# A change to a kernel

A Trainium2 kernel in raw Bass. Each change is traced through the code before it is run; then its result is given, and at the end why.

## The inputs

From the reference program:

~~~python
kernel_name = 'mk_gnn_preln_d4_gnn_r8_636a00'
~~~

The reference program's inputs, by name, type and shape:

~~~text
x: float32 [6250, 128]
src: int32 [106250]
dst: int32 [106250]
edge_attr3_4x1: float32 [106250, 4, 1]
edge_type_64: int32 [106250]
edge_weight1: float32 [106250, 1]
L0_gnn_W_self0: float32 [128, 128]
L0_gnn_W_neigh0: float32 [128, 128]
L0_gnn_b0: float32 [128]
L0_gnn_W_self1: float32 [128, 128]
L0_gnn_W_neigh1: float32 [128, 128]
L0_gnn_b1: float32 [128]
L0_gnn_W_self2: float32 [128, 128]
L0_gnn_W_neigh2: float32 [128, 128]
L0_gnn_b2: float32 [128]
L1_gnn_coeffs_t: float32 [3]
L1_gnn_lin_weight: float32 [3, 128, 128]
L1_gnn_lin_bias: float32 [3, 128]
L1_gnn_att_src: float32 [3, 1, 4, 32]
L1_gnn_att_dst: float32 [3, 1, 4, 32]
L3_gnn_weight: float32 [16, 128, 128]
L3_gnn_w_comp: float32 [64, 16]
L3_gnn_h_bias: float32 [128]
L3_gnn_loop_weight: float32 [128, 128]
~~~

## The kernel

This version passes the check below. Parts that the changes do not touch are left out, as marked.

~~~python
from contextlib import ExitStack
import concourse.bass as bass
from concourse import mybir
F32 = mybir.dt.float32
BF16 = mybir.dt.bfloat16
I32 = mybir.dt.int32
ALU = mybir.AluOpType
ACT = mybir.ActivationFunctionType
AX = mybir.AxisListType.X
P = 128
NODES = 6250
FEAT = 128
HEADS = 4
HC = FEAT // HEADS
EDGES = 106250
RELS = 64
BASES = 16
COEFS = 3
BLOCKS = -(-NODES // P)
LAST = NODES - (BLOCKS - 1) * P
ROWS = BLOCKS * P
EP = P
EC = -(-EDGES // EP)
CT = 10
CU = 6
CHUNKS = -(-EC // (CT * CU)) * CU
CI = CHUNKS // CU
CB = CT * BLOCKS
EW = CHUNKS * CT
SU = 10
SI = -(-EC // SU)
SPARE = EP * EC - EDGES
LIVE = EC - SPARE
PART_RUNS = [(0, 112), (112, P - 1)]
UNROLL = 16
HALF = UNROLL // 2
MAX_TILES = (EDGES + BLOCKS * P) // P
TILES = -(-MAX_TILES // UNROLL) * UNROLL
ITERS = TILES // UNROLL
RING = 4
W = 8
AUX = FEAT + HEADS
GB = 7
GI = BLOCKS // GB
BIG = float(2.0 ** 100)
TINY = float(2.0 ** -126)
LN_EPS = 1e-5
SLOPE = 0.2
assert 0 <= SPARE < EC and CI * CU * CT == EW and EC <= EW and GB * GI == BLOCKS
assert TILES % 8 == 0 and TILES // 8 <= P and CB <= 512
SUMS = ["sage0 F", "sage1 F", "sage2 F", "gat F",
        "rk0 F", "rk0 R", "rk1 F", "rk1 R", "rk2 F", "rk2 R", "rk3 F", "rk3 R", "rel F"]
SCALED = SUMS[3:]
ROWS_NAMED = ["sage0 F", "rk0 F", "rk0 R", "rel F"]
QUAD = 4
QUADS = TILES // QUAD
QRING = 4
WINDOW = 8
WINDOWS = TILES // WINDOW
SLOTS = 9
SLOT_BANKS = 3
PAD_BLOCKS = 44
assert TILES % PAD_BLOCKS == 0 and PAD_BLOCKS < BLOCKS
SUM_WORDS = (BLOCKS + SLOTS - 1) * AUX
WHOLE = [(0, BLOCKS)]
SEVENTHS = [(n * GB, (n + 1) * GB) for n in range(GI)]
THIRDS = [(0, 17), (17, 33), (33, BLOCKS)]
TABLES = {"sage0": WHOLE, "sage1": SEVENTHS, "sage2": SEVENTHS, "gat": SEVENTHS, "peak": WHOLE,
          "rk0": WHOLE, "rk1": THIRDS, "rk2": THIRDS, "rk3": THIRDS}
PAUSES = {"sage0 F": 5, "sage1 F": 4, "sage2 F": 14, "peak F": SI - 23}
def gnn_kernel(nc, x, src, dst, edge_attr, edge_type, edge_weight, W_self0, W_neigh0, b0, W_self1,
               W_neigh1, b1, W_self2, W_neigh2, b2, coeffs, lin_weight, lin_bias, att_src, att_dst,
               rel_weight, w_comp, h_bias, loop_weight, out):
    with ExitStack() as ctx:
        def sb(name, shape, dt=F32):
            return ctx.enter_context(nc.sbuf_tensor(name, shape, dt))
        def sem(name):
            return ctx.enter_context(nc.semaphore(name))
        def dram(name, shape, dt=F32):
            return nc.dram_tensor(name, shape, dt, kind="Internal").ap()
# ... lines 81 to 89 left out
        X = sb("X", [P, BLOCKS, FEAT])
        H = sb("H", [P, BLOCKS, FEAT])
        work = sb("work", [P, 2 * SUM_WORDS])
        K = work[:, 0:BLOCKS * FEAT].rearrange("p (b f) -> p b f", f=FEAT)
        sums_flat = {"R": work[:, 0:SUM_WORDS], "F": work[:, SUM_WORDS:]}
        SUM_OF = {key: flat.rearrange("p (b f) -> p b f", f=AUX)[:, 0:BLOCKS, :] for key, flat in sums_flat.items()}
        ACC, ACC_R = SUM_OF["F"], SUM_OF["R"]
        lists = {"F": sb("list_F", [P, TILES, W]), "R": sb("list_R", [P, TILES, W])}
        rows_of_list = {"F": sb("rows_F", [P, TILES], I32), "R": sb("rows_R", [P, TILES], I32)}
        slot_of = {"F": sb("slot_F", [1, TILES], I32), "R": sb("slot_R", [1, TILES], I32)}
        rows = sb("rows", [P, UNROLL, AUX])
        onehot = sb("onehot", [P, UNROLL, P])
        iota_i = sb("iota_i", [P, P], I32)
        part_i = sb("part_i", [P, 1], I32)
        iota = sb("iota", [P, P])
# ... lines 105 to 119 left out
        PEAK = sb("PEAK", [P, BLOCKS, HEADS])
        ADM = sb("ADM", [P, BLOCKS, 2 * HEADS])
        REC = sb("REC", [P, BLOCKS, HEADS])
# ... lines 123 to 139 left out
        PARTS = 3
        NV = PARTS * 2 * HEADS
        groups_bf = hflat[:, 0:2 * RING * P].bitcast(BF16)
        onehot4 = groups_bf[:, 0:2 * RING * P].rearrange("p (s t e) -> p s t e", s=2, t=RING)
        member4 = groups_bf[:, 2 * RING * P:].rearrange("p (s t e) -> p s t e", s=2, t=RING)
        at = 2 * RING * P
        ADM_PARTS = hflat[:, at:at + BLOCKS * NV // 2].bitcast(BF16).rearrange("p (b k h) -> p b k h", b=BLOCKS, k=PARTS)
# ... lines 147 to 152 left out
        W_REL = work[:, 0:RELS * FEAT]
        W_MIX = work[:, 2048:2048 + RELS * FEAT]
        K_LAST = work[:, 8704:8704 + BLOCKS * FEAT].rearrange("p (b f) -> p b f", f=FEAT)
        SQ = 4 * 512
        stage = lists["R"][:, :, :].rearrange("p t w -> p (t w)")[:, 0:3 * SQ].rearrange("p (s n) -> p s n", s=3)
        bases_sb = work[0:BASES, 2048 + RELS * FEAT:2048 + RELS * FEAT + 4096].rearrange("b (i o) -> b i o", o=32)
        def place(at, n, dt=F32, p=EP):
            v = work[0:p, at:at + n]
            return v if dt == F32 else v.bitcast(dt)
# ... lines 162 to 171 left out
        earlier, ones, zeros = (work[:, at:at + n // 2].bitcast(BF16) for at, n in ((EW * 15, P), (EW * 15 + 64, P), (EW * 15 + 128, 512)))
# ... lines 173 to 175 left out
        member_bf = work[0:EP, 850:850 + CU * CB // 2].bitcast(BF16).rearrange("p (s n) -> p s n", s=CU)
        rank_t = work[0:EP, 2330:2330 + CB]
        carry = work[:, 2830:2830 + BLOCKS]
        small = work[:, 2880:2880 + 5 * BLOCKS].rearrange("p (k b) -> p k b", k=5)
        small_i = work[:, 3150:3150 + BLOCKS].bitcast(I32)
        tile_no_i = work[:, 11060:11068].bitcast(I32)
        tile_no = work[:, 11068:11076]
        tile_blk = work[:, 11076:11084]
        tile_blk_i = work[:, 11084:11092].bitcast(I32)
        tile_slot = work[:, 11092:11100]
        tile_bank = work[:, 11500:11516].rearrange("p (k j) -> p k j", k=2)
        tile_slot_i = work[:, 11516:11524].bitcast(I32)
        tile_cmp = work[:, 11100:11100 + 8 * BLOCKS].rearrange("p (t b) -> p t b", b=BLOCKS)
        ps = ctx.enter_context(nc.psum_tensor("ps", [P, 8, 512], F32))
        half_of = [ps[:, SLOT_BANKS * n:SLOT_BANKS * (n + 1), :] for n in range(2)]
        raw_blank = sem("raw_blank")
        spare_ready = sem("spare_ready")
        raw_loaded = sem("raw_loaded")
        weights_loaded = sem("weights_loaded")
        x_loaded = sem("x_loaded")
        iotas = sem("iotas")
        consts = sem("consts")
        pads_ready = sem("pads_ready")
        pads_written = sem("pads_written")
# ... lines 200 to 230 left out
        share_members = sem("share_members")
        rows_turned = sem("rows_turned")
# ... lines 233 to 260 left out
        def quads_before(name):
            return QUADS * SUMS.index(name)
        def windows_before(name):
            return WINDOWS * SUMS.index(name)
        def quad_of_rows(q):
            return rows[:, q % QRING * QUAD:(q % QRING + 1) * QUAD, :].rearrange("p t f -> p (t f)")
        def quad_there(name, q):
            return 16 * (1 if name == "gat F" else QUAD) * (q // QRING + 1)
        def table_at(eng, name):
            eng.wait_ge(table_written, 16 * parts_through(name))
        def parts_through(name):
            names = list(TABLES)
            return sum(len(TABLES[other]) for other in names[:names.index(name) + 1])
        def blocks_of_tiles(engine, t):
            _, values = nc.values_load_multi_w_load_instructions(
                block_of[0:1, t:t + UNROLL], engines=(engine,), min_val=0, max_val=BLOCKS - 1,
                skip_runtime_bounds_check_because="each is a count of BLOCKS - 1 comparisons")
            return values
        def blocks_of_body(engine, i):
            _, values = nc.values_load_multi_w_load_instructions(
                block_of[0:1, bass.ds(i * UNROLL, UNROLL)], engines=(engine,), min_val=0, max_val=BLOCKS - 1,
                skip_runtime_bounds_check_because="each is a count of BLOCKS - 1 comparisons")
            return values
        def firsts_of(engine, key, w, n):
            _, values = nc.values_load_multi_w_load_instructions(
                slot_of[key][0:1, w * WINDOW:(w + n) * WINDOW].rearrange("o (w j) -> o w j", j=WINDOW)[:, :, 0], engines=(engine,),
                min_val=0, max_val=(BLOCKS - 1) * AUX,
                skip_runtime_bounds_check_because="each is AUX times a count of BLOCKS - 1 comparisons")
            return values
        def slots_of(engine, key, w):
            _, values = nc.values_load_multi_w_load_instructions(
                slot_of[key][0:1, w * WINDOW + 1:(w + 1) * WINDOW], engines=(engine,),
                min_val=0, max_val=2 * 512 + AUX,
                skip_runtime_bounds_check_because="each block has a tile, so that eight tiles in a row are of eight blocks in a row at most")
            return values
        block = ctx.enter_context(nc.Block())
        @block.sync
        def _(sp):
# ... lines 299 to 311 left out
            for k, key in enumerate("FR"):
                sp.wait_ge(blocks_ready, k + 1)
                sp.dma_start(slot_dram[key].rearrange("(p j) -> p j", j=8), tile_slot_i[0:TILES // 8, :]).then_inc(blocks_written, 16)
                if key == "F":
                    sp.dma_start(block_dram.rearrange("(p j) -> p j", j=8), tile_blk_i[0:TILES // 8, :]).then_inc(blocks_written, 16)
                sp.wait_ge(blocks_written, 32 if key == "F" else 48)
                sp.dma_start(slot_of[key][:, :], slot_dram[key].rearrange("(o t) -> o t", o=1)).then_inc(blocks_loaded, 16)
            def load_list(k, key):
                for q in range(SU):
                    sp.wait_ge(scattered[q], 16 * len(range(q, EC, SU)) * (k + 1))
                sp.dma_start(lists[key][:, :, :].rearrange("p t w -> p (t w)"),
                             list_dram[key][0:P * TILES, :].rearrange("(p t) w -> p (t w)", p=P)).then_inc(list_loaded, 16)
            n = 0
            for name, parts in TABLES.items():
# ... lines 326 to 337 left out
                if name == "peak":
# ... lines 339 to 342 left out
                    for q in range(QUADS):
                        if q < QRING:
                            sp.wait_ge(spilled[q], 16 * (QUADS // QRING))
                        else:
                            sp.wait_ge(quad_summed, quads_before("gat F") + q - QRING + 1)
                        sp.dma_start(quad_of_rows(q), gat_rows[q]).then_inc(quad_landed["gat F"][q % QRING], 16)
                if name == "sage0":
                    for q in range(4):
# ... lines 351 to 379 left out
        def _(pool):
            nc.gpsimd.iota(iota_i[:, :], pattern=[[1, P]], base=0, channel_multiplier=0).then_inc(iotas, 1)
            nc.gpsimd.iota(part_i[:, :], pattern=[[0, 1]], base=0, channel_multiplier=1).then_inc(iotas, 1)
            nc.gpsimd.iota(tile_no_i, pattern=[[1, 8]], base=0, channel_multiplier=8).then_inc(iotas, 1)
            nc.gpsimd.iota(rows_of_list["F"][:, :], pattern=[[0, TILES // PAD_BLOCKS], [P, PAD_BLOCKS]], base=0, channel_multiplier=1).then_inc(iotas, 1)
            nc.gpsimd.iota(spare_i, pattern=[[1, SPARE]], base=LIVE, channel_multiplier=EC).then_inc(iotas, 1)
            def scatter(key, c):
                pool.indirect_dma_start(out=list_dram[key], out_offset=bass.IndirectOffsetOnAxis(ap=to_row[key][:, c:c + 1], axis=0),
                                        in_=lists[key][0:EP, c, :], in_offset=None).then_inc(scattered[c % SU], 16)
            pool.wait_ge(pads_written, 32)
            for c in range(EC):
                if c % (CU * CT) == 0:
                    pool.wait_ge(records_ready, c // (CU * CT) + 1)
                if c == LIVE:
                    pool.wait_ge(spare_ready, 1)
                scatter("F", c)
            def gathers(name, from_table):
                key, n0 = name[-1], quads_before(name)
                for q in range(QUADS):
                    if n0 + q >= QRING:
                        pool.wait_ge(quad_summed, n0 + q - QRING + 1)
                    for s in range(QUAD):
                        t = q * QUAD + s
                        pool.indirect_dma_start(out=rows[:, t % UNROLL, 0:FEAT], out_offset=None, in_=from_table,
                                                in_offset=bass.IndirectOffsetOnAxis(ap=rows_of_list[key][:, t:t + 1], axis=0)
                                                ).then_inc(quad_landed[name][q % QRING], 16)
            def peak_gathers():
                for q in range(QUADS):
                    if q >= QRING:
                        pool.wait_ge(spilled[q % QRING], 16 * (q // QRING))
                        pool.wait_ge(alphas_moved, q - QRING + 1)
                    for s in range(QUAD):
                        t = q * QUAD + s
                        pool.indirect_dma_start(out=rows[:, t % UNROLL, :], out_offset=None, in_=gat_table,
                                                in_offset=bass.IndirectOffsetOnAxis(ap=rows_of_list["F"][:, t:t + 1], axis=0)
                                                ).then_inc(peak_landed[q % QRING], 16)
# ... lines 416 to 438 left out
        def _(act):
# ... lines 440 to 450 left out
            def store_window(key, w, m0, firsts):
                act.wait_ge(window_summed, m0 + w + 1)
                nc.scalar.copy(sums_flat[key][:, bass.ds(firsts[w % 10], SLOTS * AUX)].rearrange("p (k f) -> p k f", k=SLOT_BANKS),
                               half_of[w % 2][:, :, 0:SLOTS * AUX // SLOT_BANKS]).then_inc(window_stored, 1)
            def store_windows(name):
                key, m0 = name[-1], windows_before(name)
                for w in range(WINDOWS):
                    if w % 10 == 0:
                        firsts = firsts_of(mybir.EngineType.Activation, key, w, 10)
                    store_window(key, w, m0, firsts)
            def root_of(k):
                act.wait_ge(variance, k + 1)
                nc.scalar.sqrt(stat[:, 2, :], stat[:, 1, :]).then_inc(root, 1)
            def peak_pass():
                for q in range(QUADS):
                    act.wait_ge(alphas_moved, q + 1)
                    if q >= 2:
                        act.wait_ge(peak_summed, q - 1)
                    for t in range(q * QUAD, (q + 1) * QUAD):
                        for h in range(HEADS - 1):
                            ins = nc.scalar.mul(diag[:, t % (2 * QUAD), h, :], ident[:, :], share[:, t, h:h + 1])
                        ins.then_inc(diag_ready, 1)
            def share_and_sums():
                m0 = windows_before("gat F")
                for i in range(ITERS + 2):
                    for g in range(UNROLL // RING):
                        if i < ITERS:
                            act.wait_ge(rows_turned, i * (UNROLL // RING) + g + 3)
                            nc.scalar.copy(member4[:, g % 2, :, :].rearrange("p t e -> p (t e)"), ps[:, 7, :]).then_inc(turned_copied, 1)
                        if g == 0 and 1 <= i <= ITERS:
                            act.wait_ge(shares_raw, i)
# ... lines 482 to 487 left out
            def copy_turned(k):
                c = GI * k
                for g in range(GI):
                    act.wait_ge(dense_turned, c + g + 1)
                    if g >= 2:
                        act.wait_ge(dense_out, c + g - 1)
                    for n in range(2 if k < 3 else 1):
                        ins = nc.scalar.copy(turned[g % 2][n][:, :, :].rearrange("p g f -> p (g f)"),
                                             ps[:, 2 * n:2 * n + 2, :].rearrange("p k f -> p (k f)")[:, 0:GB * P])
                    ins.then_inc(dense_copied, 1)
# ... lines 498 to 512 left out
            for g in range(GI):
                act.wait_ge(dense_turned, GI * 4 + g + 1)
                nc.scalar.copy(H[:, g * GB:(g + 1) * GB, :].rearrange("p g f -> p (g f)"),
                               ps[:, g % 4 * 2:g % 4 * 2 + 2, :].rearrange("p k f -> p (k f)")[:, 0:GB * P]).then_inc(dense_copied, 1)
            store_windows("rel F")
        class Steps:
            def __init__(self, dve):
                self.dve, self.n, self.reg, self.per = dve, 0, None, 0
            def __call__(self, ins, wait=True):
                self.n += 1
                ins.then_inc(step, 1)
                if wait:
                    self.dve.wait_ge(step, self.n if self.reg is None else self.reg * self.per + (self.n - self.skipped))
            def enter(self, reg, per, start=0):
                self.reg, self.per, self.n0, self.skipped = reg, per, self.n, per * start
            def leave(self, trips):
                assert self.n - self.n0 == self.per, (self.n - self.n0, self.per)
                self.n = self.n0 + self.per * trips
                self.reg = None
        @block.vector
        def _(dve):
            v = nc.vector
            def move(into, of):
                return v.tensor_scalar(into, of, 1.0, None, ALU.mult)
            st = Steps(dve)
            dve.sem_inc(chunk_ranked, 2)
            dve.sem_inc(fetch_read, 1)
            for view, n, at in ((src_i, 1, ROWS), (dst_i, 1, ROWS), (type_i, 1, 0), (norm_f, 1, 0.0), (attr_f, HEADS, 0.0)):
                v.memset(view[:, LIVE * n:], at).then_inc(raw_blank, 1)
            dve.wait_ge(iotas, 5)
            st(v.tensor_copy(iota[:, :], iota_i[:, :]), False)
            st(v.tensor_copy(iota_bf[:, :], iota_i[:, :]), False)
            st(v.tensor_copy(part[:, :], part_i[:, :]), False)
            st(v.tensor_copy(tile_no, tile_no_i))
            v.tensor_scalar(ident[:, :], iota[:, :], part[:, 0:1], None, ALU.is_equal).then_inc(consts, 1)
            v.tensor_scalar(earlier[:, :], iota[:, :], part[:, 0:1], None, ALU.is_gt).then_inc(consts, 1)
            v.memset(ones[:, :], 1.0).then_inc(consts, 1)
            v.memset(zeros[:, :], 0.0).then_inc(consts, 1)
            v.memset(naught[:, :], 0.0).then_inc(consts, 1)
            st(v.tensor_scalar(valid[:, :], part[:, :], float(LAST), None, ALU.is_lt), False)
            st(v.memset(X[:, BLOCKS - 1, :], 0.0), False)
            for key in "FR":
                st(v.memset(lists[key][:, :, :], 0.0))
                st(v.tensor_copy(lists[key][:, :, 0], rows_of_list["F"][:, :]), False)
                if key == "F":
                    st(v.tensor_scalar(lists[key][:, :, 1], rows_of_list["F"][:, :], float(RELS), None, ALU.mult), False)
# ... lines 559 to 563 left out
            def blocks_of_nodes(key, near):
                st(v.tensor_scalar(key_t, near, 7, None, ALU.arith_shift_right))
                st(v.tensor_copy(hi_f[key], key_t))
            def records():
                st(v.tensor_tensor(self_f, src_i, dst_i, ALU.is_equal))
                for key, near, far in (("F", dst_i, src_i), ("R", src_i, dst_i)):
# ... lines 570 to 576 left out
                    st(v.tensor_tensor(rec[:, :, 0], pos_all, far, ALU.add))
                    st(v.tensor_copy(rec[:, :, 3:3 + HEADS], attr_f.rearrange("p (c h) -> p c h", h=HEADS)))
                rec = lists["F"][0:EP, 0:EW, :]
                st(v.scalar_tensor_tensor(out=rec[:, :, 1], in0=src_i, scalar=float(RELS), in1=type_i, op0=ALU.mult, op1=ALU.add))
                st(v.tensor_copy(rec[:, :, 7], norm_f))
            def members(key, i, t, m0):
                dve.wait_ge(chunk_summed, i * CU + (m0 + t + 1))
                hi = hi_f[key][:, bass.ds(i * CU * CT + t * CT, CT)].unsqueeze(2).to_broadcast([EP, CT, BLOCKS])
                v.tensor_tensor(member_bf[:, t, :].rearrange("p (c b) -> p c b", b=BLOCKS), hi,
                                iota[0:EP, 0:BLOCKS].unsqueeze(1).to_broadcast([EP, CT, BLOCKS]),
                                ALU.is_equal).then_inc(chunk_members, 1)
            blocks_of_nodes("F", dst_i)
            for k, key in enumerate("FR"):
                m0 = 2 * k * CHUNKS
                with dve.Fori(0, CI) as i:
                    for t in range(CU):
                        members(key, i, t, m0)
                if k == 0:
                    dve.wait_ge(pads_written, 32)
                    records()
                dve.wait_ge(counts_closed, k + 1)
                st(v.tensor_reduce(small[:, 0, :], ps[:, 6, 0:CB].rearrange("p (c b) -> p b c", b=BLOCKS), AX, ALU.add))
                st(v.tensor_scalar(small_i, small[:, 0, :], float(P - 1), None, ALU.add))
                st(v.tensor_scalar(small_i, small_i, 7, None, ALU.arith_shift_right))
# ... lines 601 to 623 left out
                v.tensor_copy(tile_slot_i, tile_slot).then_inc(blocks_ready, 1)
                m0 += CHUNKS
                with dve.Fori(0, CI) as i:
                    st.enter(i, 3 * CU + 3)
                    for t in range(CU):
                        members(key, i, t, m0)
                    for t in range(CU):
                        dve.wait_ge(chunk_summed, i * CU + (m0 + t + 1 + CU))
                        rank3 = rank_t.rearrange("p (c b) -> p c b", b=BLOCKS)
                        st(v.tensor_tensor(rank3, ps[0:EP, t % 3, 0:CB].rearrange("p (c b) -> p c b", b=BLOCKS),
                                           carry[0:EP, :].unsqueeze(1).to_broadcast([EP, CT, BLOCKS]), ALU.add))
                        st(v.tensor_tensor(rank_t, rank_t, member_bf[:, t, :], ALU.mult))
                        st(v.tensor_reduce(pos_f[:, t * CT:(t + 1) * CT], rank3, AX, ALU.add), False)
                        v.tensor_tensor(carry, carry, ps[:, 3 + t % 3, 0:BLOCKS], ALU.add).then_inc(chunk_ranked, 1)
                        dve.wait_ge(chunk_ranked, i * CU + (k * CHUNKS + t + 1 + 2))
                    st(v.tensor_copy(key_n, pos_f))
                    st(v.tensor_scalar(key_q, key_n, 7, None, ALU.arith_shift_right))
                    st(v.tensor_scalar(key_n, key_n, P - 1, None, ALU.bitwise_and))
                    v.scalar_tensor_tensor(out=to_row[key][:, bass.ds(i * CU * CT, CU * CT)], in0=key_n, scalar=float(TILES),
                                           in1=key_q, op0=ALU.mult, op1=ALU.add).then_inc(records_ready, 1)
                    st.leave(CI)
# ... lines 645 to 660 left out
            def name_rows(key, word):
                if word == 1:
                    v.tensor_copy(rows_of_list[key][:, :], lists[key][:, :, 1]).then_inc(rows_named, 1)
                else:
                    v.tensor_copy(rows_of_list[key][:, :], lists[key][:, :, 0]).then_inc(rows_named, 1)
            def wide(a):
                return a.unsqueeze(2).to_broadcast([P, BLOCKS, FEAT])
            def heads(a):
                return a.rearrange("p b (h c) -> p (b h) c", c=HC)
            def over_heads(a):
                return a.rearrange("p b h -> p (b h)").unsqueeze(2).to_broadcast([P, BLOCKS * HEADS, HC])
            def norm_relu(k, K=K, parts=()):
# ... lines 673 to 679 left out
                st(v.reciprocal(stat[:, 3, :], stat[:, 2, :]))
                for lo, hi in parts:
                    v.scalar_tensor_tensor(out=H[:, lo:hi, :], in0=H[:, lo:hi, :], scalar=0.0,
                                           in1=stat[:, 3, lo:hi].unsqueeze(2).to_broadcast([P, hi - lo, FEAT]), op0=ALU.max, op1=ALU.mult).then_inc(dense_in, 1)
                if parts:
                    return None
                return v.scalar_tensor_tensor(out=H[:, :, :], in0=H[:, :, :], scalar=0.0, in1=wide(stat[:, 3, :]), op0=ALU.max, op1=ALU.mult)
            def members_of_window(name, w):
                m0, L = windows_before(name), lists[name[-1]]
                if m0 + w >= 2:
                    dve.wait_ge(window_stored, m0 + w - 1)
                for q in (2 * w, 2 * w + 1):
                    slots = slice(q % QRING * QUAD, (q % QRING + 1) * QUAD)
                    v.tensor_tensor(onehot[:, slots, :], iota[:, :].unsqueeze(1).to_broadcast([P, QUAD, P]),
                                    L[:, q * QUAD:(q + 1) * QUAD, 2].unsqueeze(2).to_broadcast([P, QUAD, P]),
                                    ALU.is_equal).then_inc(quad_members, 1)
            def scale_quad(name, q, weights, aux):
                slots, tiles = slice(q % QRING * QUAD, (q % QRING + 1) * QUAD), slice(q * QUAD, (q + 1) * QUAD)
                dve.wait_ge(quad_landed[name][q % QRING], quad_there(name, q))
                if aux is not None:
                    st(move(rows[:, slots, FEAT:AUX], aux[:, tiles, :]), False)
                at = rows[:, slots, 0:FEAT]
                if weights is None:
                    v.tensor_tensor(at, at, lists[name[-1]][:, tiles, 7].unsqueeze(2).to_broadcast([P, QUAD, FEAT]), ALU.mult).then_inc(quad_scaled, 1)
                else:
                    at = at.rearrange("p t (h c) -> p t h c", c=HC)
                    v.tensor_tensor(at, at, weights[:, tiles, :].unsqueeze(3).to_broadcast([P, QUAD, HEADS, HC]), ALU.mult).then_inc(quad_scaled, 1)
            def sums_begin(name):
                v.memset(SUM_OF[name[-1]][:, 0, :], 0.0).then_inc(sums_clear, 1)
                members_of_window(name, 0)
            def sums_end(name):
                dve.wait_ge(window_stored, windows_before(name) + WINDOWS)
            def block_sums(name, weights=None, aux=None):
                sums_begin(name)
                for w in range(WINDOWS):
                    if name in SCALED:
                        scale_quad(name, 2 * w, weights, aux)
                    if w + 1 < WINDOWS:
                        members_of_window(name, w + 1)
                    if name in SCALED:
                        scale_quad(name, 2 * w + 1, weights, aux)
                sums_end(name)
            def dense(k):
                pair, c = k < 3, GI * k
                def mean_of(g):
                    blocks = slice(g * GB, (g + 1) * GB)
                    if g >= 2:
                        dve.wait_ge(dense_turned, c + g - 1)
                    v.tensor_tensor(means[g % 2][:, :, :], ACC[:, blocks, 0:FEAT],
                                    rdeg[:, blocks].unsqueeze(2).to_broadcast([P, GB, FEAT]), ALU.mult).then_inc(dense_in, 1)
                if pair:
                    mean_of(0)
# ... lines 732 to 752 left out
            for g in range(FEAT // 8):
                dve.wait_ge(rel_mixed, g + 1)
                v.tensor_copy(W_MIX.rearrange("p (r o) -> p o r", o=FEAT)[:, g * 8:(g + 1) * 8, :],
                              ps[:, 6 + g % 2, :].rearrange("p (o r) -> p o r", r=RELS)).then_inc(rel_copied, 1)
            dve.wait_ge(list_loaded, 16)
            st(v.tensor_copy(rows_of_list["F"][:, :], lists["F"][:, :, 1]))
            v.tensor_scalar(rows_of_list["F"][:, :], rows_of_list["F"][:, :], 6, None, ALU.arith_shift_right).then_inc(rows_named, 1)
            st(v.memset(rows[:, :, FEAT:], 1.0), False)
            dve.wait_ge(rel_kept, 16)
            for k in range(3):
                block_sums(f"sage{k} F")
                if k == 0:
                    st(v.tensor_scalar(rdeg[:, :], ACC[:, :, FEAT], 1.0, None, ALU.max))
                    st(v.reciprocal(rdeg[:, :], rdeg[:, :]))
                table_at(dve, f"sage{k}")
                dense(k)
            st(v.tensor_tensor(X[:, :, :], X[:, :, :], H[:, :, :], ALU.add))
            st(norm_relu(1))
            dense(3)
            for vec, into in ((a_src, PEAK[:, :, :]), (a_dst, ADM[:, :, 0:HEADS])):
                st(v.tensor_tensor(K, H[:, :, :], vec[:, :].unsqueeze(1).to_broadcast([P, BLOCKS, FEAT]), ALU.mult))
                st(v.tensor_reduce(into, K.rearrange("p b (h c) -> p b h c", c=HC), AX, ALU.add))
            v.memset(peak_tile[:, 0, 1:2], 0.0).then_inc(table_ready, 1)
# ... lines 776 to 779 left out
            def peak_largest(q, j, blk):
                dve.wait_ge(peak_read, q + 1)
                if q or j:
                    dve.wait_ge(peak_added, q * QUAD + j)
                at = ADM[:, bass.ds(blk, 1), HEADS:].rearrange("p b h -> p (b h)")
                v.tensor_tensor(at, at, peak4[:, q % 2, j * HEADS:(j + 1) * HEADS], ALU.max).then_inc(peak_added, 1)
            def peak_operands(q, between):
                slots, tiles = slice(q % 2 * QUAD, (q % 2 + 1) * QUAD), slice(q * QUAD, (q + 1) * QUAD)
                node = lists["F"][:, tiles, 2].unsqueeze(2).to_broadcast([P, QUAD, P])
                numbers = iota[:, :].unsqueeze(1).to_broadcast([P, QUAD, P])
                dve.wait_ge(peak_landed[q % QRING], 16 * QUAD * (q // QRING + 1))
                move(share[:, tiles, :], rows[:, q % QRING * QUAD:(q % QRING + 1) * QUAD, FEAT:AUX]).then_inc(alphas_moved, 1)
                v.tensor_tensor(onehot[:, slots, :], numbers, node, ALU.is_equal).then_inc(peak_members, 1)
                between(0)
                v.tensor_tensor(absent[:, slots, :], numbers, node, ALU.not_equal).then_inc(peak_members, 1)
                between(1)
                dve.wait_ge(alphas_moved, q + 1)
                v.tensor_tensor(diag[:, slots, HEADS - 1, :], ident[:, :].unsqueeze(1).to_broadcast([P, QUAD, P]),
                                share[:, tiles, HEADS - 1].unsqueeze(2).to_broadcast([P, QUAD, P]), ALU.mult).then_inc(peak_members, 1)
                between(2)
            def peaks_of(q):
                dve.wait_ge(peak_summed, q + 1)
                v.tensor_reduce(peak4[:, q % 2, :], ps[:, q % 2 * QUAD:(q % 2 + 1) * QUAD, :].rearrange("p k (h e) -> p (k h) e", h=HEADS),
                                AX, ALU.max).then_inc(peak_read, 1)
# ... lines 804 to 806 left out
                def between(j):
                    if q >= 2:
                        peak_largest(q - 2, j, blk[(q - 2) % QRING * QUAD + j])
# ... lines 810 to 813 left out
            for q in (QUADS - 2, QUADS - 1):
                for j in range(QUAD):
                    peak_largest(q, j, blk[q % QRING * QUAD + j])
                if q == QUADS - 2:
                    peaks_of(QUADS - 1)
            dve.wait_ge(peak_added, TILES)
            table_at(dve, "peak")
            st(v.tensor_tensor(PEAK[:, :, :], ADM[:, :, HEADS:], ADM[:, :, 0:HEADS], ALU.add))
            st(v.scalar_tensor_tensor(out=ADM[:, :, HEADS:], in0=PEAK[:, :, :], scalar=SLOPE, in1=PEAK[:, :, :], op0=ALU.mult, op1=ALU.max))
            st(v.tensor_copy(ident_bf, ident[:, :]), False)
            st(v.tensor_copy(ADM_PARTS[:, :, 0, :], ADM[:, :, :]))
            st(v.tensor_tensor(adm_rest, ADM[:, :, :], ADM_PARTS[:, :, 0, :], ALU.subtract))
            st(v.tensor_copy(ADM_PARTS[:, :, 1, :], adm_rest))
            st(v.tensor_tensor(adm_rest, adm_rest, ADM_PARTS[:, :, 1, :], ALU.subtract))
            st(v.tensor_copy(ADM_PARTS[:, :, 2, :], adm_rest))
            def members_of(i, g):
                dve.wait_ge(rows_turned, i * (UNROLL // RING) + g + 1)
                v.tensor_tensor(onehot4[:, g % 2, :, :], iota[:, :].unsqueeze(1).to_broadcast([P, RING, P]),
                                lists["F"][:, i * UNROLL + g * RING:i * UNROLL + (g + 1) * RING, 2].unsqueeze(2).to_broadcast([P, RING, P]),
                                ALU.is_equal).then_inc(share_members, 1)
            def exponents(i):
                dve.wait_ge(fetched, i + 1)
                v.tensor_copy(parts16.rearrange("p t k h -> p (t k h)"), ps[:, 6, 0:UNROLL * NV]).then_inc(fetch_read, 1)
                dve.wait_ge(fetch_read, i + 2)
                st(v.tensor_tensor(adm16, parts16[:, :, 2, :], parts16[:, :, 1, :], ALU.add))
                st(v.tensor_tensor(adm16, adm16, parts16[:, :, 0, :], ALU.add))
                dve.wait_ge(shares_exp, i + 1)
                st(v.tensor_tensor(alpha16[:, 0, :, :], share[:, i * UNROLL:(i + 1) * UNROLL, :], adm16[:, :, 0:HEADS], ALU.add))
                st(v.scalar_tensor_tensor(out=alpha16[:, 1, :, :], in0=alpha16[:, 0, :, :], scalar=SLOPE, in1=alpha16[:, 0, :, :], op0=ALU.mult, op1=ALU.max))
                st(v.tensor_tensor(alpha16[:, 1, :, :], alpha16[:, 1, :, :], adm16[:, :, HEADS:], ALU.subtract))
                v.tensor_scalar(alpha16[:, 1, :, :], alpha16[:, 1, :, :], 0.0, None, ALU.min).then_inc(shares_raw, 1)
            for i in range(ITERS + 2):
# ... lines 846 to 850 left out
                for g in range(UNROLL // RING):
# ... lines 852 to 857 left out
                    if k >= 0 and g % 2 == 0 and 2 * k + g // 2 + 1 < WINDOWS:
                        members_of_window("gat F", 2 * k + g // 2 + 1)
            sums_end("gat F")
            st(v.tensor_scalar(REC[:, :, :], ACC[:, :, FEAT:AUX], 1e-16, None, ALU.add))
            st(v.reciprocal(REC[:, :, :], REC[:, :, :]))
            st(v.tensor_copy(H[:, :, :], ACC[:, :, 0:FEAT]))
            st(v.tensor_tensor(heads(H[:, :, :]), heads(H[:, :, :]), over_heads(REC[:, :, :]), ALU.mult))
            st(v.tensor_tensor(X[:, :, :], X[:, :, :], H[:, :, :], ALU.add))
            name_rows("F", 0)
            st(norm_relu(2))
            v.tensor_scalar(H[:, BLOCKS - 1, :], H[:, BLOCKS - 1, :], valid[:, 0:1], None, ALU.mult).then_inc(table_ready, 1)
            dve.wait_ge(table_ready, parts_through("rk0"))
            st(v.tensor_tensor(X[:, :, :], X[:, :, :], H[:, :, :], ALU.add))
            for k in range(4):
                if k:
                    table_at(dve, f"rk{k}")
                for key in "FR":
                    if k == 0 and key == "R":
                        dve.wait_ge(list_loaded, 32)
                        name_rows("R", 0)
                    attr = lists[key][:, :, 3:3 + HEADS]
                    block_sums(f"rk{k} {key}", weights=attr, aux=attr if k == 0 else None)
                n = AUX if k == 0 else FEAT
                for lo, hi in THIRDS:
                    A, count = ACC[:, lo:hi, 0:FEAT], hi - lo
# ... lines 883 to 900 left out
            for u in range(4):
                dve.wait_ge(rel_product, u + 1)
                if u == 3:
                    dve.wait_ge(rel_written[0], 16)
                v.tensor_copy(stage[:, u % 3, :], ps[:, 4 * (u % 2):4 * (u % 2) + 4, :].rearrange("p k f -> p (k f)")).then_inc(rel_staged, 1)
            def three_blocks(i, last):
                for n in range(12):
                    dve.wait_ge(rel_product, i * 12 + (5 + n))
                    dve.wait_ge(rel_written[(n + 1) % 3], i * 64 + 16 * ((4 + n) // 3))
                    v.tensor_copy(stage[:, (n + 1) % 3, :], ps[:, 4 * (n % 2):4 * (n % 2) + 4, :].rearrange("p k f -> p (k f)")).then_inc(rel_staged, 1)
                    if n % 4 == 3 and not last:
                        move(held[:, n // 4, :], H[:, bass.ds(i * 3 + (4 + n // 4), 1), :].rearrange("p b f -> p (b f)")).then_inc(block_held, 1)
            with dve.Fori(0, (BLOCKS - 1) // 3 - 1) as i:
                three_blocks(i, False)
            three_blocks((BLOCKS - 1) // 3 - 1, True)
            dve.wait_ge(rel_staged, 4 * BLOCKS)
            for g in range(GI):
                dve.wait_ge(dense_out, GI * 4 + g + 1)
                bank = g % 4 * 2
                v.tensor_tensor(H[:, g * GB:(g + 1) * GB, :], ps[:, bank:bank + 2, :].rearrange("p k f -> p (k f)")[:, 0:GB * P].rearrange("p (g f) -> p g f", f=FEAT),
                                bias[:, 4, :].unsqueeze(1).to_broadcast([P, GB, FEAT]), ALU.add).then_inc(loop_added, 1)
            dve.wait_ge(loop_added, GI)
            block_sums("rel F")
            for lo, hi in THIRDS:
                A, xv = ACC[:, lo:hi, 0:FEAT], X[:, lo:hi, :]
                st(v.tensor_tensor(A, A, H[:, lo:hi, :], ALU.add))
                v.scalar_tensor_tensor(out=xv, in0=A, scalar=0.0, in1=xv, op0=ALU.max, op1=ALU.add).then_inc(result_ready, 1)
        @block.tensor
        def _(pe):
            mm, tr = nc.tensor.matmul, nc.tensor.transpose
            pe.sem_inc(chunk_summed, CU)
            pe.sem_inc(rows_turned, 2)
            pe.wait_ge(consts, 5)
            for k in range(2):
                mm(ps[:, 6, 0:CB], ones[0:EP, :], zeros[0:EP, 0:CB], start=True, stop=False)
                with pe.Fori(0, CI) as i:
                    for t in range(CU):
                        pe.wait_ge(chunk_members, i * CU + (2 * k * CHUNKS + t + 1))
                        mm(ps[:, 6, 0:CB], ones[0:EP, :], member_bf[:, t, :], start=False, stop=False, skip_group_check=True).then_inc(chunk_summed, 1)
                mm(ps[:, 6, 0:CB], ones[0:EP, :], zeros[0:EP, 0:CB], start=False, stop=True).then_inc(counts_closed, 1)
                with pe.Fori(0, CI) as i:
                    for t in range(CU):
# ... lines 943 to 955 left out
            pe.wait_ge(gat_mixed, 4)
            tr(ps[:, 7, 0:FEAT], mean[:, 0, :], ident[:, :]).then_inc(gat_turned, 1)
            for g in range(FEAT // 8):
                pe.wait_ge(bases_loaded, 16 * (g // 4 + 1))
# ... lines 960 to 964 left out
            def sum_quad(name, w, second, width, offsets):
# ... lines 966 to 986 left out
                if second:
                    if m0 + w:
                        pe.wait_ge(window_stored, m0 + w)
                    mm(half[:, 0:width], ident[:, :], sums_flat[key][:, bass.ds(offsets["firsts"][w % 2], width)],
                       start=False, stop=True, skip_group_check=True).then_inc(window_summed, 1)
            def block_sums(name, width=FEAT):
                offsets = {}
                pe.wait_ge(sums_clear, SUMS.index(name) + 1)
                for w in range(WINDOWS):
                    for second in range(2):
                        sum_quad(name, w, second, width, offsets)
            def turn(dst_bank, of, j):
                return tr(ps[:, dst_bank + j // 4, (j % 4) * P:(j % 4 + 1) * P], of, ident[:, :])
# ... lines 1000 to 1042 left out
            for i in range(ITERS + 2):
                if i < ITERS:
                    blk = blocks_of_tiles(mybir.EngineType.PE, i * UNROLL)
                for g in range(UNROLL // RING):
                    if i < ITERS:
                        pe.wait_ge(share_members, i * (UNROLL // RING) + g + 1)
                        for t in range(RING):
                            ins = mm(ps[:, 7, t * P:(t + 1) * P], onehot4[:, g % 2, t, :], ident_bf, start=True, stop=True)
                        ins.then_inc(rows_turned, 1)
                    if i >= 2:
                        if i == 2 and g == 0:
                            pe.wait_ge(sums_clear, SUMS.index("gat F") + 1)
                        sum_quad("gat F", (i - 2) * 2 + g // 2, g % 2, AUX, offsets)
                    if i < ITERS:
                        pe.wait_ge(turned_copied, i * (UNROLL // RING) + g + 1)
                        if g == 0:
                            pe.wait_ge(fetch_read, i + 1)
# ... lines 1060 to 1077 left out
            def product(n, slot):
                q = n % 4
                for c in range(4):
                    ins = mm(ps[:, 4 * (n % 2) + c, :], held[:, slot, :],
                             W_REL[:, (4 * q + c) * 512:(4 * q + c + 1) * 512], start=True, stop=True)
                ins.then_inc(rel_product, 1)
# ... lines 1084 to 1103 left out
_INS = ["x", "src", "dst", "edge_attr3_4x1", "edge_type_64", "edge_weight1", "L0_gnn_W_self0", "L0_gnn_W_neigh0", "L0_gnn_b0",
# ... lines 1105 to 1107 left out
def kernel(**inputs):
# ... lines 1109 to 1114 left out
    for name in _INS:
        a = _np.ascontiguousarray(inputs[name])
        arrays[f"in_{name}_dram"] = a
        args.append(nc.dram_tensor(f"in_{name}_dram", a.shape, _mybir.dt.from_np(a.dtype), kind="ExternalInput").ap())
    args.append(nc.dram_tensor("out_0_dram", (NODES, FEAT), _mybir.dt.float32, kind="ExternalOutput").ap())
# ... lines 1120 to 1123 left out
~~~

## The check

Each version is built for the chip and then run in the instruction-level simulator with its race detector on. The run must end, and the outputs must be finite and agree with the reference within bounds. A version can fail by a data race, a semaphore race, a deadlock, NaN or inf, wrong values, a read of memory that it has not written, or a refusal by the build. The simulator fills memory that was never written with NaN and refuses most reads of bytes that still belong to an earlier tile. The race detector takes semaphore waits and drains, with what follows from them, as order. Queue order serves between TensorE's matmuls and transposes, except in the row-tile case below; on another engine it does not order a compute instruction's write after an earlier compute instruction's read, whatever the distance. It also counts as data races, when nothing orders them, two engines on one PSUM bank and 32-partition quadrant, reads included; two matmuls from different row tiles of one tiling mode into one bank and quadrant; and two Pool instructions in which different Q7 cores both read or both write the same 16 partitions, the cores being counted from each operand's start partition. A wait on an engine's compute instruction covers its earlier compute instructions. Most reads of SBUF or PSUM bytes last written under another tensor's name are refused, padding included.

## Change 1, to the kernel above

~~~diff
--- before.py
+++ after.py
@@ -187,6 +187,8 @@
         tile_slot_i = work[:, 11516:11524].bitcast(I32)
         tile_cmp = work[:, 11100:11100 + 8 * BLOCKS].rearrange("p (t b) -> p t b", b=BLOCKS)
         ps = ctx.enter_context(nc.psum_tensor("ps", [P, 8, 512], F32))
+        numbers_of = {"gat F": ps[:, 6, 512 - P:512]}
+        numbers_ps = ps[:, 7, 512 - P:512]
         half_of = [ps[:, SLOT_BANKS * n:SLOT_BANKS * (n + 1), :] for n in range(2)]
         raw_blank = sem("raw_blank")
         spare_ready = sem("spare_ready")
@@ -542,6 +544,7 @@
             dve.wait_ge(iotas, 5)
             st(v.tensor_copy(iota[:, :], iota_i[:, :]), False)
             st(v.tensor_copy(iota_bf[:, :], iota_i[:, :]), False)
+            st(v.tensor_copy(numbers_ps, iota_i[:, :]), False)
             st(v.tensor_copy(part[:, :], part_i[:, :]), False)
             st(v.tensor_copy(tile_no, tile_no_i))
             v.tensor_scalar(ident[:, :], iota[:, :], part[:, 0:1], None, ALU.is_equal).then_inc(consts, 1)
@@ -583,7 +586,7 @@
                 dve.wait_ge(chunk_summed, i * CU + (m0 + t + 1))
                 hi = hi_f[key][:, bass.ds(i * CU * CT + t * CT, CT)].unsqueeze(2).to_broadcast([EP, CT, BLOCKS])
                 v.tensor_tensor(member_bf[:, t, :].rearrange("p (c b) -> p c b", b=BLOCKS), hi,
-                                iota[0:EP, 0:BLOCKS].unsqueeze(1).to_broadcast([EP, CT, BLOCKS]),
+                                numbers_ps[0:EP, 0:BLOCKS].unsqueeze(1).to_broadcast([EP, CT, BLOCKS]),
                                 ALU.is_equal).then_inc(chunk_members, 1)
             blocks_of_nodes("F", dst_i)
             for k, key in enumerate("FR"):
@@ -630,9 +633,10 @@
                     for t in range(CU):
                         dve.wait_ge(chunk_summed, i * CU + (m0 + t + 1 + CU))
                         rank3 = rank_t.rearrange("p (c b) -> p c b", b=BLOCKS)
-                        st(v.tensor_tensor(rank3, ps[0:EP, t % 3, 0:CB].rearrange("p (c b) -> p c b", b=BLOCKS),
-                                           carry[0:EP, :].unsqueeze(1).to_broadcast([EP, CT, BLOCKS]), ALU.add))
-                        st(v.tensor_tensor(rank_t, rank_t, member_bf[:, t, :], ALU.mult))
+                        ahead = ps[0:EP, t % 3, 0:CB]
+                        ahead3 = ahead.rearrange("p (c b) -> p c b", b=BLOCKS)
+                        st(v.tensor_tensor(ahead3, ahead3, carry[0:EP, :].unsqueeze(1).to_broadcast([EP, CT, BLOCKS]), ALU.add))
+                        st(v.tensor_tensor(rank_t, ahead, member_bf[:, t, :], ALU.mult))
                         st(v.tensor_reduce(pos_f[:, t * CT:(t + 1) * CT], rank3, AX, ALU.add), False)
                         v.tensor_tensor(carry, carry, ps[:, 3 + t % 3, 0:BLOCKS], ALU.add).then_inc(chunk_ranked, 1)
                         dve.wait_ge(chunk_ranked, i * CU + (k * CHUNKS + t + 1 + 2))
@@ -686,11 +690,12 @@
                 return v.scalar_tensor_tensor(out=H[:, :, :], in0=H[:, :, :], scalar=0.0, in1=wide(stat[:, 3, :]), op0=ALU.max, op1=ALU.mult)
             def members_of_window(name, w):
                 m0, L = windows_before(name), lists[name[-1]]
+                numbers = numbers_of.get(name, numbers_ps)
                 if m0 + w >= 2:
                     dve.wait_ge(window_stored, m0 + w - 1)
                 for q in (2 * w, 2 * w + 1):
                     slots = slice(q % QRING * QUAD, (q % QRING + 1) * QUAD)
-                    v.tensor_tensor(onehot[:, slots, :], iota[:, :].unsqueeze(1).to_broadcast([P, QUAD, P]),
+                    v.tensor_tensor(onehot[:, slots, :], numbers.unsqueeze(1).to_broadcast([P, QUAD, P]),
                                     L[:, q * QUAD:(q + 1) * QUAD, 2].unsqueeze(2).to_broadcast([P, QUAD, P]),
                                     ALU.is_equal).then_inc(quad_members, 1)
             def scale_quad(name, q, weights, aux):
@@ -759,6 +764,7 @@
             v.tensor_scalar(rows_of_list["F"][:, :], rows_of_list["F"][:, :], 6, None, ALU.arith_shift_right).then_inc(rows_named, 1)
             st(v.memset(rows[:, :, FEAT:], 1.0), False)
             dve.wait_ge(rel_kept, 16)
+            st(v.tensor_copy(numbers_ps, iota[:, :]))
             for k in range(3):
                 block_sums(f"sage{k} F")
                 if k == 0:
@@ -820,6 +826,7 @@
             table_at(dve, "peak")
             st(v.tensor_tensor(PEAK[:, :, :], ADM[:, :, HEADS:], ADM[:, :, 0:HEADS], ALU.add))
             st(v.scalar_tensor_tensor(out=ADM[:, :, HEADS:], in0=PEAK[:, :, :], scalar=SLOPE, in1=PEAK[:, :, :], op0=ALU.mult, op1=ALU.max))
+            st(v.tensor_copy(numbers_of["gat F"], iota[:, :]), False)
             st(v.tensor_copy(ident_bf, ident[:, :]), False)
             st(v.tensor_copy(ADM_PARTS[:, :, 0, :], ADM[:, :, :]))
             st(v.tensor_tensor(adm_rest, ADM[:, :, :], ADM_PARTS[:, :, 0, :], ALU.subtract))
@@ -828,7 +835,7 @@
             st(v.tensor_copy(ADM_PARTS[:, :, 2, :], adm_rest))
             def members_of(i, g):
                 dve.wait_ge(rows_turned, i * (UNROLL // RING) + g + 1)
-                v.tensor_tensor(onehot4[:, g % 2, :, :], iota[:, :].unsqueeze(1).to_broadcast([P, RING, P]),
+                v.tensor_tensor(onehot4[:, g % 2, :, :], numbers_of["gat F"].unsqueeze(1).to_broadcast([P, RING, P]),
                                 lists["F"][:, i * UNROLL + g * RING:i * UNROLL + (g + 1) * RING, 2].unsqueeze(2).to_broadcast([P, RING, P]),
                                 ALU.is_equal).then_inc(share_members, 1)
             def exponents(i):
@@ -868,6 +875,7 @@
             v.tensor_scalar(H[:, BLOCKS - 1, :], H[:, BLOCKS - 1, :], valid[:, 0:1], None, ALU.mult).then_inc(table_ready, 1)
             dve.wait_ge(table_ready, parts_through("rk0"))
             st(v.tensor_tensor(X[:, :, :], X[:, :, :], H[:, :, :], ALU.add))
+            st(v.tensor_copy(numbers_ps, iota[:, :]))
             for k in range(4):
                 if k:
                     table_at(dve, f"rk{k}")
@@ -920,6 +928,7 @@
                 v.tensor_tensor(H[:, g * GB:(g + 1) * GB, :], ps[:, bank:bank + 2, :].rearrange("p k f -> p (k f)")[:, 0:GB * P].rearrange("p (g f) -> p g f", f=FEAT),
                                 bias[:, 4, :].unsqueeze(1).to_broadcast([P, GB, FEAT]), ALU.add).then_inc(loop_added, 1)
             dve.wait_ge(loop_added, GI)
+            st(v.tensor_copy(numbers_ps, iota[:, :]))
             block_sums("rel F")
             for lo, hi in THIRDS:
                 A, xv = ACC[:, lo:hi, 0:FEAT], X[:, lo:hi, :]
~~~

### Trace

1. The hunks, in order.
- New views: `numbers_of["gat F"]` is bank 6, columns 384 to 511; `numbers_ps` is bank 7, columns 384 to 511. Both are fp32 on all 128 partitions.
- Setup: VectorE copies `iota_i` into `numbers_ps`, with no wait of its own.
- `members` reads `numbers_ps[:, 0:49]` in place of `iota`.
- Ranking loop: the add of `carry` is done in place in bank `t % 3`, and the multiply reads that bank.
- `members_of_window` reads bank 6 for "gat F" and bank 7 for the other sums.
- `numbers_ps` is refilled before the sage loop, before the rk loop and before "rel F".
- Bank 6 columns 384 to 511 are filled after the peak pass.
- `members_of` reads bank 6.

2. Operand legality. Every new PSUM write is fp32 by VectorE. The Trainium skill, "PSUM — Partial Sum Buffer", allows that, and limits a VectorE instruction to one tensor input from PSUM. `members` pairs bank 7 with `hi_f`; its definition is left out, and it is written from `key_t` and is likely a work view in SBUF. The add pairs `ahead3` with `carry` (SBUF), the multiply pairs `ahead` with `member_bf` (SBUF), and the one-hot compares pair PSUM with `lists` (SBUF). Each has one PSUM input at most. No space is added.

3. Step counts. Each added `st` raises `self.n` and increments `step` together, outside any `enter`. The ranking loop still has three `st` per `t` plus three after, matching `3 * CU + 3`. The setup copy is followed by `st(v.tensor_copy(tile_no, tile_no_i))`, which waits and so covers it before `members`.

4. `members` reading bank 7. In the counting loops TensorE writes `ps[:, 6, 0:CB]` with CB = 490. In the ranking loops VectorE reads banks 0 to 5, and the matmul lines for them are left out. Bank 7 is written by `tr(ps[:, 7, 0:FEAT], ...)` after `pe.wait_ge(gat_mixed, 4)`, which stands after both passes in TensorE's stream; what increments `gat_mixed` is left out. No printed line shows a collision here.

5. In-place write into bank `t % 3`. Can it meet the next matmul into that bank? The earlier version read this bank at the same place. The new write and read come before `tensor_tensor(carry, ...).then_inc(chunk_ranked, 1)`, and a wait on that instruction covers the earlier ones. TensorE's wait on `chunk_ranked` is left out. For `t = 0`, both new accesses lie between `chunk_summed` and `chunk_ranked`, the interval that already held the read. The values are the same, (ahead + carry) times member.

6. Sage, rk and rel windows. `half_of` spans banks 0 to 2 and 3 to 5, so the printed window traffic leaves bank 7 alone. The refill before sage follows the `rel_mixed` copies out of banks 6 and 7 and the wait on `rel_kept`. The refill before "rel F" follows `dve.wait_ge(loop_added, GI)`. Does `dense(k)` overwrite bank 7 between sage sums? `copy_turned` reads banks 0 to 3, but the banks of the dense outputs are left out, so that point stays open.

7. The bank 6 fill after the peak pass. It follows `dve.wait_ge(peak_added, TILES)`, which descends from the last `peak_summed` through `peak_read`, so the peak matmuls into banks 4 to 7 are finished. The following `st(v.tensor_copy(ADM_PARTS[:, :, 0, :], ...))` waits and covers the fill.

8. Who else uses bank 6 in the gat pass? `exponents(i)` waits on `fetched` and then reads `ps[:, 6, 0:UNROLL * NV]`. NV = 3 · 2 · 4 = 24, so these are columns 0 to 383. That bank is freshly produced for each `i`. On TensorE, `pe.wait_ge(turned_copied, ...)` and `pe.wait_ge(fetch_read, i + 1)` at `g == 0` stand directly before left-out lines. `fetch_read` is incremented by the bank 6 read, so the writes it guards are TensorE's fetch writes into bank 6, one group per `(i, g)`. The new reads use columns 384 to 511 of the same bank on all four quadrants. The addresses are disjoint, but the check counts two engines on one bank and quadrant as a race, and the Trainium skill, "PSUM — Partial Sum Buffer", reports a collision for disjoint columns too.

9. Ordering of `members_of` against the fetch. Let n = 4i + g. TensorE pre-increments `rows_turned` by 2, so after turn n completes it holds n + 3. `members_of(n)` waits for n + 1, which means turn n − 2 is done.
- n = 0 and n = 1 need values 1 and 2, which the pre-increments already meet.
- n = 2 needs 3, which is turn 0 done.
- Fetch 0 stands after turn 0 in TensorE's stream and waits on `turned_copied >= 1`, ScalarE's copy of bank 7, which itself needs `rows_turned >= 3`.
- So after turn 0, `members_of(2)` may read bank 6 on VectorE while ScalarE copies and TensorE then writes bank 6 for fetch 0.

10. Is there a chain from the read to the write, or back? Before fetch 0, TensorE has waited on `share_members >= 1` only, which covers `members_of(0)`. `members_of(1)` raises it to 2, and TensorE waits for 2 at turn 1, after fetch 0. So the read of `members_of(1)` is not ordered before fetch 0. In the other direction, `members_of(1)` waits only on `rows_turned >= 2`, and no TensorE increment after fetch 0 reaches it; `fetched >= 1` comes after all four groups of i = 0. The calls to `members_of` sit in left-out lines, but a wait on `fetched` before `members_of(1)` could never be met, since turn 1 needs that instruction first.

11. Middle and last trips. TILES = 880 and ITERS = 55. For i = 27, g = 1, n = 109: `members_of` waits for 110, turn 107 done. Fetch 108 is queued after turn 108 and has seen `share_members >= 109`, covering only n = 108. The pair is unordered again. For n = 219, fetch 218 has the same relation. `members_of_window("gat F", ...)` also reads bank 6 and waits only on `window_stored`, which adds more such pairs.

12. Weighing. Steps 3 to 5 and 7 close on the printed lines, step 2 does but for the left-out definition of `hi_f`, and the open point in step 6 about dense banks has no printed evidence of a fault. The bank 6 conflict follows from the semaphore values: the ring of two in `onehot4` lets VectorE run one or two groups ahead of the fetch writes. The detector judges by order rather than timing, so it applies on every schedule. The fetch matmul lines themselves are left out, and their bank is fixed by the `exponents` read. The forecast is a PSUM bank conflict at the first trip of the gat pass, between VectorE's read in `members_of(1)` and TensorE's write for fetch 0.

Verdict before the run: it fails with a data race (chance of passing: 5 in 100).

### Result

The version failed with a data race.

~~~text
PsumBankConflict: PSUM bank conflict (core 0): PE WRITE(ps) and the earlier DVE READ(ps) both use PSUM bank 6, partitions 0-31, and nothing orders them: the earlier instruction is DVE instruction #4003 and engine PE is only synchronized with DVE instructions through #4001.
Prior Instruction I-76175 : DVE TensorTensor wait:S[rows_turned]>=3 out=[dt.bfloat16@H_set:[[12544, 128], [1, 512]]] in=[dt.float32@ps_set+3456:[[4096, 128], [0, 4], [1, 128]], dt.float32@list_F_set+66:[[7040, 128], [8, 4], [0, 128]]] op=AluOpType.is_equal  update:S[share_members]++1
Current Instruction I-115855 :  PE Matmult out=[dt.float32@ps_set+3072:[[4096, 128], [1, 24]]] in=[dt.bfloat16@H_set:R[PE_tmp_115853][[12544, 128], [1, 24]], dt.bfloat16@H_set+1024:[[12544, 128], [1, 128]]] start_tensor_calc=True stop_tensor_calc=True tile_size=(128, 128) tile_position=(0, 0) 
~~~

## Trying a fix

Step 9 found it: DVE #4003, waiting `rows_turned` >= 3 with list offset 66 (tiles 8 to 11), is `members_of(2)`; PE's 24-column write at 3072 is bank 6. "gat F" windows share the slip, so both readers need `iota` in SBUF.

~~~diff
--- before.py
+++ after.py
@@ -188,5 +188,5 @@
         tile_cmp = work[:, 11100:11100 + 8 * BLOCKS].rearrange("p (t b) -> p t b", b=BLOCKS)
         ps = ctx.enter_context(nc.psum_tensor("ps", [P, 8, 512], F32))
-        numbers_of = {"gat F": ps[:, 6, 512 - P:512]}
+        numbers_of = {"gat F": iota[:, :]}
         numbers_ps = ps[:, 7, 512 - P:512]
         half_of = [ps[:, SLOT_BANKS * n:SLOT_BANKS * (n + 1), :] for n in range(2)]
@@ -827,5 +827,4 @@
             st(v.tensor_tensor(PEAK[:, :, :], ADM[:, :, HEADS:], ADM[:, :, 0:HEADS], ALU.add))
             st(v.scalar_tensor_tensor(out=ADM[:, :, HEADS:], in0=PEAK[:, :, :], scalar=SLOPE, in1=PEAK[:, :, :], op0=ALU.mult, op1=ALU.max))
-            st(v.tensor_copy(numbers_of["gat F"], iota[:, :]), False)
             st(v.tensor_copy(ident_bf, ident[:, :]), False)
             st(v.tensor_copy(ADM_PARTS[:, :, 0, :], ADM[:, :, :]))
~~~

Both gat readers take the same numbers from SBUF, so no one-hot compare touches bank 6 there; the dropped copy removes one step and its count together. Bank 7 stays for the other sums and is refilled after the gat pass. The remaining risk is that the left-out dense outputs overwrite its columns 384 to 511 between sage sums; groups of 896 columns likely leave them alone. Chance of passing: 88 in 100.

The patched version passed the check.

The patched version passed, so the detector accepts the gat pass with the compares reading `iota`, and the values agree; it was not run on a chip. The patch cures the fault and gives up the gat part of the move to PSUM. The two readers were not tested apart. "Need `iota` in SBUF" is too strong: an order against the fetch writes would serve too. The 896-column remark guessed at left-out lines.

## Why change 1 failed

The rule, stated in the check and the message, is that two engines on one bank and quadrant need an order, whatever the columns. Before the change the only VectorE read of bank 6 printed in the gat loop was the one in `exponents`, which `fetched` and `fetch_read` order against the fetch writes. A chip is exposed as well: the Trainium skill, "PSUM — Partial Sum Buffer", reports a collision error and wrong reads for disjoint columns of one bank.

The trace in hindsight. Steps 8 to 10 decided it: disjoint columns of bank 6, with `members_of` running up to two groups ahead of the fetch. Step 12 named "VectorE's read in `members_of(1)`"; the reported read is that of group 2, set down in step 9, while group 1 is unordered by the same counts.

Step 8 inferred the fetch's bank from the `exponents` read, and the message bears it out. Steps 4, 5 and 6 rested on left-out lines, so step 12 was wrong to count 4 and 5 as closed on the printed ones. The patched version keeps those bank 7 reads and the in-place add, which settles them for the check.

Step 11 called its pair at n = 109 unordered too soon. For i > 0 the wait `fetch_read >= i + 1` is met by the read in `exponents(i - 1)`, which covers VectorE's earlier instructions, and the place of that call among the `members_of` calls is left out. Only for i = 0 does the pre-increment alone meet it. This doubt does not reach n = 219: `members_of(219)` waits for turn 217, which stands in TensorE's stream after the wait that `exponents(53)` meets, so that wait cannot cover the read. The second suspect in step 11, the bank 6 read of `members_of_window("gat F", ...)`, is gone from the patched version; alone it was not run.

To carry over. When an operand moves from SBUF into spare columns of a PSUM bank, list every other engine's access to the same bank and quadrants for as long as the operand is kept there, and check that a semaphore wait or a drain orders each one against each new read or write. Count pre-incremented semaphores, since they let the reader run ahead of the writer.
